# A change to a kernel

A Trainium2 kernel in Tile. Each change is traced through the code before it is run; then its result is given, and at the end why.

## The kernel

This version passes the check below.

~~~python
from contextlib import ExitStack
import concourse.bass as bass
import concourse.tile as tile
from concourse import mybir
from concourse.masks import make_identity
from concourse._compat import with_exitstack
F32 = mybir.dt.float32
AF = mybir.ActivationFunctionType
ALU = mybir.AluOpType
AX = mybir.AxisListType
P = 128
S = 32
Q = P // S
EPS = 1e-5
TINY = 1.1754944e-38
STRIDE = 26.010
PLACE = {
    "LD": -51.04, "ST0": -21.84, "A": 0.00, "R": 3.27, "P0": 4.29, "AP0": 6.24, "MX1": 7.17,
    "MX2": 11.19, "TX": 18.91, "QK0": 47.48, "QE0": 49.33, "QK1": 50.16, "QE1": 52.47,
    "QK2": 58.50, "QE2": 60.35, "QK3": 67.17, "QE3": 69.02, "V": 94.91, "SC": 98.41,
    "VE": 98.53, "M": 99.62, "SM1": 100.87, "SMS": 102.08, "EXP": 103.43, "SM2": 105.41,
    "SMN": 109.08, "MS1": 110.43, "MS2": 113.43, "TS": 121.70, "O": 134.56, "OE": 135.70,
    "C1": 136.41, "Y": 141.76, "Y1": 145.32, "P1": 146.97, "AP1": 148.29, "L": 149.66,
    "E": 155.93, "E1": 156.18, "EE": 157.55, "E2": 158.85, "BT": 160.42, "BE": 160.69,
    "GT": 161.59, "GE": 163.11, "U": 164.27, "U1": 167.89, "UE": 168.70, "U2": 169.45,
    "UP": 170.26, "U3": 172.86, "P2": 174.18, "AP2": 175.50, "NX": 179.26, "NE": 180.33,
    "C3": 180.33, "Z": 182.93, "Z1": 188.34, "P3": 190.02, "AP3": 191.34, "OUT": 195.06,
}
@with_exitstack
def kernel_body(
    ctx: ExitStack,
    tc: tile.TileContext,
    x: bass.AP,
    adj: bass.AP,
    b0: bass.AP,
    wq: bass.AP,
    bq: bass.AP,
    wk: bass.AP,
    bk: bass.AP,
    wv: bass.AP,
    bv: bass.AP,
    wo: bass.AP,
    bo: bass.AP,
    w2: bass.AP,
    a2: bass.AP,
    beta: bass.AP,
    w3: bass.AP,
    b3: bass.AP,
    out: bass.AP,
):
    nc = tc.nc
    B, N, D = x.shape
    H = 8
    HD = D // H
    C = D // P
    assert N == P and D == 512 and B % 2 == 0
    QK_SCALE = 1.0 / HD**0.5
    ALPHA = 0.2
    const = ctx.enter_context(tc.tile_pool(name="const", bufs=1))
    work = ctx.enter_context(tc.tile_pool(name="work", bufs=2))
    small = ctx.enter_context(tc.tile_pool(name="small", bufs=4))
    dram = ctx.enter_context(
        tc.tile_pool(name="dram", bufs=2, space=bass.MemoryType.DRAM)
    )
    psum = ctx.enter_context(
        tc.tile_pool(name="psum", bufs=2, space=bass.MemoryType.PSUM)
    )
    def mm_tile(name):
        return psum.tile([P, 512], F32, tag="mm", name=name, bufs=4)
    def tr_tile(name):
        return psum.tile([P, C, P], F32, tag="tr", name=name, bufs=2)
    def tiny(name, n, size=1):
        return small.tile([P, size], F32, tag=name, name=f"{name}_{n}")
    adj_sb = const.tile([P, P], F32, tag="adj", name="adj_sb")
    nc.sync.dma_start(out=adj_sb, in_=adj)
    b0_sb = const.tile([P, 1], F32, tag="b0", name="b0_sb")
    nc.scalar.dma_start(out=b0_sb, in_=b0.rearrange("(p o) -> p o", o=1))
    xg = {}
    def load(b):
        xg[b] = work.tile([P, D], F32, tag="xg", name=f"xg_{b}", bufs=4)
        nc.sync.dma_start(out=xg[b], in_=x[b])
    load(0)
    load(1)
    def weight(w, name):
        t = const.tile([P, C, D], F32, tag=name, name=name)
        nc.sync.dma_start(out=t, in_=w.rearrange("(c p) f -> p c f", p=P))
        return t
    def turned_weight(w, name):
        t = const.tile([P, C, D], F32, tag=name, name=name)
        v = w.rearrange("(q c s) f -> q s c f", q=Q, s=S)
        for q in range(Q):
            nc.sync.dma_start(out=t[q * S : (q + 1) * S], in_=v[q])
        return t
    def column(v, name):
        t = const.tile([P, C], F32, tag=name, name=name)
        nc.scalar.dma_start(out=t, in_=v.rearrange("(c p) -> p c", p=P))
        return t
    def row(v, offset, size, name, pool=const, tag=None):
        t = pool.tile([P, size], F32, tag=tag or name, name=name)
        nc.scalar.dma_start(
            out=t,
            in_=bass.AP(
                tensor=v.tensor, offset=v.offset + offset, ap=[[0, P], [1, size]]
            ),
        )
        return t
    wq_sb = turned_weight(wq, "wq_sb")
    wk_sb = turned_weight(wk, "wk_sb")
    wv_sb = turned_weight(wv, "wv_sb")
    wo_sb = weight(wo, "wo_sb")
    w2_sb = weight(w2, "w2_sb")
    w3_sb = weight(w3, "w3_sb")
    bq_sb = column(bq, "bq_sb")
    bk_sb = column(bk, "bk_sb")
    bv_sb = column(bv, "bv_sb")
    bo_bc = row(bo, 0, D, "bo_bc")
    a_bc = [row(a2, i * D, D, f"a{i}_bc", work, "junk") for i in range(2)]
    beta_c = row(beta, 0, 1, "beta_c")
    b3_bc = row(b3, 0, D, "b3_bc")
    ident = const.tile([P, P], F32, tag="ident", name="ident")
    make_identity(nc, ident)
    neg_half = const.tile([P, 1], F32, tag="neg_half", name="neg_half")
    nc.gpsimd.memset(neg_half, -0.5)
    beta_id = const.tile([P, P], F32, tag="beta_id", name="beta_id")
    def transposed(src, name):
        ps = tr_tile(f"ps_{name}")
        nc.tensor.transpose(ps[:, 0, :], src, ident)
        t = const.tile([P, P], F32, tag=name, name=name)
        nc.vector.tensor_copy(t, ps[:, 0, :])
        return t
    adjT = transposed(adj_sb, "adjT")
    mask = const.tile([P, P], F32, tag="mask", name="mask")
    naT = const.tile([P, P], F32, tag="naT", name="naT")
    wa_bc = [
        const.tile([P, D], F32, tag=f"wa{i}", name=f"wa{i}_bc") for i in range(2)
    ]
    def prepare_mask():
        nc.vector.tensor_scalar(mask, adj_sb, -1.0, 1.0, op0=ALU.mult, op1=ALU.add)
        nc.vector.tensor_scalar(mask, mask, -1e9, None, op0=ALU.mult)
    def prepare_norm():
        deg = tiny("deg", 0)
        nc.vector.tensor_reduce(deg, adj_sb, AX.X, ALU.add)
        pos = tiny("pos", 0)
        nc.vector.tensor_scalar(pos, deg, 0.0, None, op0=ALU.is_gt)
        dis = tiny("dis", 0)
        nc.vector.tensor_scalar(dis, deg, TINY, None, op0=ALU.max)
        nc.gpsimd.tensor_tensor(dis, dis, neg_half, ALU.pow)
        nc.vector.tensor_tensor(dis, dis, pos, ALU.mult)
        na = work.tile([P, P], F32, tag="e", name="na_rows")
        nc.vector.tensor_scalar(na, adj_sb, dis, None, op0=ALU.mult)
        ps = tr_tile("ps_naT")
        nc.tensor.transpose(ps[:, 0, :], na, ident)
        nc.vector.tensor_scalar(naT, ps[:, 0, :], dis, None, op0=ALU.mult)
    def prepare_row():
        ps = mm_tile("ps_bo")
        for k in range(C):
            nc.tensor.matmul(
                ps,
                lhsT=bv_sb[:, k : k + 1].to_broadcast([P, P]),
                rhs=wo_sb[:, k, :],
                start=(k == 0),
                stop=(k == C - 1),
            )
        nc.vector.tensor_tensor(bo_bc, ps, bo_bc, ALU.add)
    def prepare_logits():
        nc.vector.tensor_scalar(beta_id, ident, beta_c, None, op0=ALU.mult)
        for i in range(2):
            col = tiny(f"wa_col{i}", 0, C)
            for c in range(C):
                prod = work.tile([P, D], F32, tag="m", name=f"prod_{i}_{c}")
                nc.vector.scalar_tensor_tensor(
                    prod,
                    w2_sb[:, c, :],
                    1.0,
                    a_bc[i],
                    op0=ALU.mult,
                    op1=ALU.mult,
                    accum_out=col[:, c : c + 1],
                )
            ps = tr_tile(f"ps_wa{i}")
            for c in range(C):
                nc.tensor.transpose(
                    ps[:, c, :], col[:, c : c + 1].to_broadcast([P, P]), ident
                )
            nc.vector.tensor_copy(wa_bc[i], ps.rearrange("p c f -> p (c f)"))
    mean_var, scale_shift = {}, {}
    r0, x1, dx, xT, qT, kT, pqk = {}, {}, {}, {}, {}, {}, {}
    scores, probs, sums, dp, sT, v, oT = {}, {}, {}, {}, {}, {}, {}
    x2, s12, e, bT, gT, pu, m, x3, nx, o = ({} for _ in range(10))
    def stats(t, key):
        st = tiny("st", key, 6)
        nc.vector.bn_stats(st, t)
        mean_var[key] = tiny("mv", key, 2)
        nc.vector.bn_aggr(mean_var[key], st)
    def norm(key, shift=None):
        mv = mean_var.pop(key)
        rstd = tiny("rstd", key)
        nc.gpsimd.tensor_scalar(rstd, mv[:, 1:2], EPS, None, op0=ALU.add)
        nc.gpsimd.tensor_tensor(rstd, rstd, neg_half, ALU.pow)
        mean = mv[:, 0:1]
        if shift is not None:
            mean = tiny("mean", key)
            nc.gpsimd.tensor_scalar(
                mean, mv[:, 0:1], shift, shift, op0=ALU.add, op1=ALU.subtract
            )
        off = tiny("off", key)
        nc.gpsimd.tensor_scalar(off, mean, rstd, -1.0, op0=ALU.mult, op1=ALU.mult)
        scale_shift[key] = rstd, off
    def apply(dst, src, key):
        rstd, off = scale_shift.pop(key)
        nc.scalar.activation(dst, src, AF.Identity, bias=off, scale=rstd)
    def product(ps, lhs, w):
        for k in range(C):
            nc.tensor.matmul(
                ps, lhsT=lhs(k), rhs=w[:, k, :], start=(k == 0), stop=(k == C - 1)
            )
    def ST0(b):
        stats(xg[b], f"l0_{b}")
    def A(b):
        r0[b] = mm_tile(f"ps_a_{b}")
        nc.tensor.matmul(r0[b], lhsT=adjT, rhs=xg[b], start=True, stop=True)
    def R(b):
        ps = r0[b]
        r0[b] = tiny("r", b)
        nc.vector.tensor_reduce(r0[b], ps, AX.X, ALU.max)
        nc.vector.tensor_scalar(r0[b], r0[b], b0_sb, 0.0, op0=ALU.add, op1=ALU.max)
    def P0(b):
        norm(f"l0_{b}", r0.pop(b))
    def AP0(b):
        x1[b] = work.tile([P, D], F32, tag="x1", name=f"x1_{b}", bufs=8)
        apply(x1[b], xg.pop(b), f"l0_{b}")
    def MX1(b):
        dx[b] = dram.tile([P, D], F32, tag="dx", name=f"dx_{b}")
        nc.sync.dma_start(out=dx[b], in_=x1[b])
    def MX2(b):
        t = work.tile([P, Q, P], F32, tag="xB", name=f"xB_{b}")
        src = dx.pop(b)
        for j in range(Q):
            nc.sync.dma_start(
                out=t[j * S : (j + 1) * S],
                in_=src[:, j * P : (j + 1) * P].rearrange("(i s) f -> s i f", s=S),
            )
        dx[b] = t
    def C1(b):
        nc.gpsimd.tensor_tensor(x1[b], x1[b], bo_bc, ALU.add)
    def TX(b):
        if b % 2 == 0:
            xT[b] = work.tile([P, C, 2 * P], F32, tag="xT", name=f"xT_{b}", bufs=3)
            xT[b + 1] = xT[b]
        half = xT[b][:, :, (b % 2) * P : (b % 2 + 1) * P]
        nc.vector.transpose(
            half.rearrange("p c (q s) -> p q c s", s=S),
            dx.pop(b).rearrange("p q (c s) -> p q c s", s=S),
        )
    def QK(b, i):
        b0_ = b - b % 2
        if b % 2 == 0 and i == 0:
            for t, name in ((qT, "qT"), (kT, "kT")):
                t[b] = work.tile([P, C, 2 * P], F32, tag=name, name=f"{name}_{b}")
                t[b + 1] = t[b]
        c = 2 * (b % 2) + i // 2
        dst, w, bias = ((qT, wq_sb, bq_sb), (kT, wk_sb, bk_sb))[i % 2]
        ps = mm_tile(f"ps_qk{i}_{b}")[:, : 2 * P]
        for k in range(C):
            nc.tensor.matmul(
                ps,
                lhsT=w[:, k, c * P : (c + 1) * P],
                rhs=xT[b0_][:, k, :],
                start=(k == 0),
                stop=(k == C - 1),
            )
        pqk[b, i] = dst[b0_][:, c, :], ps, bias[:, c : c + 1]
    def QE(b, i):
        dst, ps, bias = pqk.pop((b, i))
        nc.scalar.activation(dst, ps, AF.Identity, bias=bias)
    def SC(b):
        cols = slice((b % 2) * P, (b % 2 + 1) * P)
        scores[b] = [
            psum.tile([P, H // 2, P], F32, tag="sc", name=f"ps_s_{b}_{par}")
            for par in range(2)
        ]
        for c in range(C):
            for par in range(2):
                rows = slice(par * HD, (par + 1) * HD)
                nc.tensor.matmul(
                    scores[b][par][:, c, :],
                    lhsT=qT[b][rows, c, cols],
                    rhs=kT[b][rows, c, cols],
                    start=True,
                    stop=True,
                )
        qT.pop(b), kT.pop(b)
    def V(b):
        ps = mm_tile(f"ps_v_{b}")
        t = xT.pop(b)
        cols = slice((b % 2) * P, (b % 2 + 1) * P)
        product(ps, lambda k: t[:, k, cols], wv_sb)
        v[b] = ps
    def VE(b):
        t = work.tile([P, D], F32, tag="v", name=f"v_{b}", bufs=3)
        nc.scalar.copy(t, v[b])
        v[b] = t
    def M(b):
        s = work.tile([P, H, P], F32, tag="s", name=f"s_{b}")
        for par, ps in enumerate(scores.pop(b)):
            nc.vector.scalar_tensor_tensor(
                s[:, par * C : (par + 1) * C, :],
                ps,
                QK_SCALE,
                mask[:, None, :].to_broadcast([P, C, P]),
                op0=ALU.mult,
                op1=ALU.add,
            )
        probs[b] = s
    def SM1(b):
        s = probs[b]
        mx = tiny("mx", b, H)
        nc.vector.tensor_reduce(mx, s, AX.X, ALU.max)
        sums[b] = mx
    def SMS(b):
        s, mx = probs[b], sums.pop(b)
        nc.vector.tensor_tensor(
            s, s, mx[:, :, None].to_broadcast([P, H, P]), ALU.subtract
        )
    def EXP(b):
        nc.scalar.activation(probs[b], probs[b], AF.Exp)
    def SM2(b):
        sm = tiny("sm", b, H)
        nc.vector.tensor_reduce(sm, probs[b], AX.X, ALU.add)
        nc.vector.reciprocal(sm, sm)
        sums[b] = sm
    def SMN(b):
        s, sm = probs.pop(b), sums.pop(b)
        t = work.tile([P, Q, H, S], F32, tag="sP", name=f"sP_{b}")
        nc.vector.tensor_tensor(
            t.rearrange("p q h s -> p h q s"),
            s.rearrange("p h (q s) -> p h q s", s=S),
            sm[:, :, None, None].to_broadcast([P, H, Q, S]),
            ALU.mult,
        )
        probs[b] = t
    def MS1(b):
        dp[b] = dram.tile([P, Q, H * S], F32, tag="dp", name=f"dp_{b}")
        nc.sync.dma_start(
            out=dp[b], in_=probs.pop(b).rearrange("p q h s -> p q (h s)")
        )
    def MS2(b):
        t = work.tile([P, Q, H, S], F32, tag="sB", name=f"sB_{b}")
        src = dp.pop(b)
        for j in range(Q):
            nc.sync.dma_start(
                out=t[j * S : (j + 1) * S].rearrange("p q h s -> p q (h s)"),
                in_=src[:, j, :].rearrange("(i s) f -> s i f", s=S),
            )
        dp[b] = t
    def TS(b):
        sT[b] = work.tile([P, H, P], F32, tag="sT", name=f"sT_{b}")
        nc.vector.transpose(
            sT[b].rearrange("p h (q s) -> p q h s", s=S), dp.pop(b)
        )
    def O(b):
        ps = tr_tile(f"ps_o_{b}")
        t, vb = sT.pop(b), v.pop(b)
        for c in range(C):
            for par in range(2):
                h = 2 * c + par
                nc.tensor.matmul(
                    ps[par * HD : (par + 1) * HD, c, :],
                    lhsT=vb[:, h * HD : (h + 1) * HD],
                    rhs=t[:, par * C + c, :],
                    start=True,
                    stop=True,
                )
        oT[b] = ps
    def evacuate(held, b, name):
        t = work.tile([P, C, P], F32, tag=name, name=f"{name}_{b}")
        nc.scalar.copy(t, held[b])
        held[b] = t
    def OE(b):
        evacuate(oT, b, "oT")
    def Y(b):
        ps = mm_tile(f"ps_y_{b}")
        t = oT.pop(b)
        product(ps, lambda k: t[:, k, :], wo_sb)
        x2[b] = ps
    def Y1(b):
        t = work.tile([P, D], F32, tag="x2", name=f"x2_{b}", bufs=3)
        nc.vector.tensor_tensor(t, x2[b], x1.pop(b), ALU.add)
        x2[b] = t
        stats(t, f"l1_{b}")
    def P1(b):
        norm(f"l1_{b}")
    def AP1(b):
        apply(x2[b], x2[b], f"l1_{b}")
    def L(b):
        s12[b] = tiny("s12", b, 2)
        junk = work.tile([P, D], F32, tag="junk", name=f"junk_{b}")
        for i in range(2):
            nc.vector.scalar_tensor_tensor(
                junk,
                x2[b],
                1.0,
                wa_bc[i],
                op0=ALU.mult,
                op1=ALU.mult,
                accum_out=s12[b][:, i : i + 1],
            )
    def E(b):
        ps = tr_tile(f"ps_e_{b}")
        nc.tensor.transpose(ps[:, 0, :], s12[b][:, 1:2].to_broadcast([P, P]), ident)
        e[b] = ps
    def E1(b):
        z = work.tile([P, P], F32, tag="z", name=f"z_{b}")
        nc.vector.tensor_scalar(z, e[b][:, 0, :], s12.pop(b)[:, 0:1], None, op0=ALU.add)
        t = work.tile([P, P], F32, tag="e", name=f"e_{b}")
        nc.vector.scalar_tensor_tensor(t, z, ALPHA, z, op0=ALU.mult, op1=ALU.max)
        nc.vector.tensor_tensor(t, t, adj_sb, ALU.mult)
        nmx = tiny("nmx", b)
        nc.vector.tensor_reduce(nmx, t, AX.X, ALU.max, negate=True)
        e[b] = t, nmx
    def EE(b):
        t, nmx = e[b]
        rs = tiny("rs", b)
        nc.scalar.activation(t, t, AF.Exp, bias=nmx, accum_out=rs)
        e[b] = t, rs
    def E2(b):
        t, rs = e[b]
        nc.vector.reciprocal(rs, rs)
        nc.vector.scalar_tensor_tensor(
            t, t, rs, beta_id, op0=ALU.mult, op1=ALU.add
        )
        e[b] = t
    def BT(b):
        ps = tr_tile(f"ps_bT_{b}")
        nc.tensor.transpose(ps[:, 0, :], e.pop(b), ident)
        bT[b] = ps
    def BE(b):
        t = work.tile([P, P], F32, tag="bT", name=f"bT_{b}")
        nc.scalar.copy(t, bT[b][:, 0, :])
        bT[b] = t
    def GT(b):
        ps = tr_tile(f"ps_gT_{b}")
        t = bT.pop(b)
        for c in range(C):
            nc.tensor.matmul(
                ps[:, c, :],
                lhsT=x2[b][:, c * P : (c + 1) * P],
                rhs=t,
                start=True,
                stop=True,
            )
        gT[b] = ps
    def GE(b):
        evacuate(gT, b, "gT")
    def U(b):
        pu[b] = mm_tile(f"ps_u_{b}")
        t = gT.pop(b)
        product(pu[b], lambda k: t[:, k, :], w2_sb)
    def U1(b):
        m[b] = work.tile([P, D], F32, tag="m", name=f"m_{b}")
        nc.vector.tensor_scalar(m[b], pu[b], 0.0, None, op0=ALU.min)
    def UE(b):
        nc.scalar.activation(m[b], m[b], AF.Exp)
    def U2(b):
        x3[b] = work.tile([P, D], F32, tag="x3", name=f"x3_{b}", bufs=3)
        nc.vector.scalar_tensor_tensor(
            x3[b], m.pop(b), -1.0, pu.pop(b), op0=ALU.add, op1=ALU.max
        )
    def UP(b):
        nc.gpsimd.tensor_tensor(x3[b], x3[b], x2.pop(b), ALU.add)
    def U3(b):
        stats(x3[b], f"l2_{b}")
    def P2(b):
        norm(f"l2_{b}")
    def AP2(b):
        apply(x3[b], x3[b], f"l2_{b}")
    def NX(b):
        ps = tr_tile(f"ps_nx_{b}")
        for c in range(C):
            nc.tensor.matmul(
                ps[:, c, :],
                lhsT=x3[b][:, c * P : (c + 1) * P],
                rhs=naT,
                start=True,
                stop=True,
            )
        nx[b] = ps
    def NE(b):
        evacuate(nx, b, "nx")
    def C3(b):
        nc.gpsimd.tensor_tensor(x3[b], x3[b], b3_bc, ALU.add)
    def Z(b):
        ps = mm_tile(f"ps_z_{b}")
        t = nx.pop(b)
        product(ps, lambda k: t[:, k, :], w3_sb)
        o[b] = ps
    def Z1(b):
        t = work.tile([P, D], F32, tag="o", name=f"o_{b}", bufs=3)
        nc.vector.tensor_tensor(t, o[b], x3.pop(b), ALU.add)
        o[b] = t
        stats(t, f"l3_{b}")
    def P3(b):
        norm(f"l3_{b}")
    def AP3(b):
        apply(o[b], o[b], f"l3_{b}")
    def OUT(b):
        nc.sync.dma_start(out=out[b], in_=o.pop(b))
    steps = {f.__name__: f for f in (
        ST0, A, R, P0, AP0, MX1, MX2, C1, TX, SC, V, VE, M, SM1, SMS, EXP, SM2, SMN, MS1, MS2, TS,
        O, OE, Y, Y1, P1, AP1, L, E, E1, EE, E2, BT, BE, GT, GE, U, U1, UE, U2, UP, U3,
        P2, AP2, NX, NE, C3, Z, Z1, P3, AP3, OUT,
    )}
    for i in range(4):
        steps[f"QK{i}"] = lambda b, i=i: QK(b, i)
        steps[f"QE{i}"] = lambda b, i=i: QE(b, i)
    steps["LD"] = lambda b: load(b) if b >= 2 else None
    order = sorted(
        (b * STRIDE + PLACE[name], name, b) for name in steps for b in range(B)
    )
    order = [
        (PLACE["A"] + 0.5 * STRIDE, "mask", None),
        (PLACE["V"] + 0.5, "row", None),
        (PLACE["L"] - STRIDE, "logits", None),
        (PLACE["NX"] - STRIDE, "norm", None),
        *order,
    ]
    steps["mask"] = lambda _: prepare_mask()
    steps["row"] = lambda _: prepare_row()
    steps["logits"] = lambda _: prepare_logits()
    steps["norm"] = lambda _: prepare_norm()
    with tc.manual_schedule():
        for _, name, b in sorted(order, key=lambda z: z[0]):
            steps[name](b)
_INS = [
    "x",
    "adj",
    "L0_gnn_b",
    "L1_gnn_Wq",
    "L1_gnn_bq",
    "L1_gnn_Wk",
    "L1_gnn_bk",
    "L1_gnn_Wv",
    "L1_gnn_bv",
    "L1_gnn_Wo",
    "L1_gnn_bo",
    "L2_gnn_W",
    "L2_gnn_a",
    "L2_gnn_beta",
    "L3_gnn_weight",
    "L3_gnn_bias",
]
def kernel(**inputs):
    import numpy as np
    import concourse.bacc as bacc
    from concourse.bass_utils import run_bass_kernel_spmd
    nc = bacc.Bacc("TRN2", target_bir_lowering=False, num_devices=1)
    arrays, args = {}, []
    for name in _INS:
        a = np.ascontiguousarray(inputs[name])
        arrays[f"in_{name}"] = a
        args.append(
            nc.dram_tensor(
                f"in_{name}", a.shape, mybir.dt.from_np(a.dtype), kind="ExternalInput"
            ).ap()
        )
    shape = tuple(inputs["x"].shape)
    args.append(nc.dram_tensor("out_x", shape, F32, kind="ExternalOutput").ap())
    with tile.TileContext(nc) as tc:
        kernel_body(tc, *args)
    r = run_bass_kernel_spmd(nc, [arrays], core_ids=[0])
    return r.results[0]["out_x"]
~~~

## The check

Each version is built for the chip and then run in the instruction-level simulator with its race detector on. The run must end, and the outputs must be finite and agree with the reference within bounds. A version can fail by a data race, a semaphore race, a deadlock, NaN or inf, wrong values, a read of memory that it has not written, or a refusal by the build. The simulator fills memory that was never written with NaN and refuses most reads of bytes that still belong to an earlier tile. Tile gives a tile its slot at its first write; tiles of one tag take their slots in the order in which the code first writes them, while other ready work may be reordered; a deadlock over slots is found when the kernel is built.

## Change 1, to the kernel above

~~~diff
--- before.py
+++ after.py
@@ -13,19 +13,160 @@
 Q = P // S
 EPS = 1e-5
 TINY = 1.1754944e-38
-STRIDE = 26.010
-PLACE = {
-    "LD": -51.04, "ST0": -21.84, "A": 0.00, "R": 3.27, "P0": 4.29, "AP0": 6.24, "MX1": 7.17,
-    "MX2": 11.19, "TX": 18.91, "QK0": 47.48, "QE0": 49.33, "QK1": 50.16, "QE1": 52.47,
-    "QK2": 58.50, "QE2": 60.35, "QK3": 67.17, "QE3": 69.02, "V": 94.91, "SC": 98.41,
-    "VE": 98.53, "M": 99.62, "SM1": 100.87, "SMS": 102.08, "EXP": 103.43, "SM2": 105.41,
-    "SMN": 109.08, "MS1": 110.43, "MS2": 113.43, "TS": 121.70, "O": 134.56, "OE": 135.70,
-    "C1": 136.41, "Y": 141.76, "Y1": 145.32, "P1": 146.97, "AP1": 148.29, "L": 149.66,
-    "E": 155.93, "E1": 156.18, "EE": 157.55, "E2": 158.85, "BT": 160.42, "BE": 160.69,
-    "GT": 161.59, "GE": 163.11, "U": 164.27, "U1": 167.89, "UE": 168.70, "U2": 169.45,
-    "UP": 170.26, "U3": 172.86, "P2": 174.18, "AP2": 175.50, "NX": 179.26, "NE": 180.33,
-    "C3": 180.33, "Z": 182.93, "Z1": 188.34, "P3": 190.02, "AP3": 191.34, "OUT": 195.06,
+SIGNAL = 0.12
+class Step:
+    def __init__(self, engine, cost, *after, takes=(), soon=0.0, batches=None):
+        self.engine, self.cost, self.after = engine, cost, after
+        self.takes, self.soon = dict(takes), soon
+        self.batches = batches or (lambda b: True)
+    def buffers(self, b):
+        return {p: r for p, r in self.takes.items() if b % 2 == 0 or p not in PAIRS}
+    def others(self, name, b):
+        if name.endswith("+"):
+            return [(name[:-1], b), (name[:-1], b ^ 1)]
+        if name.endswith("-1"):
+            return [(name[:-2], b - 1)]
+        if name.endswith("-2"):
+            return [(name[:-2], b - 2)]
+        if name.endswith("@"):
+            return [(name[:-1], 0)]
+        return [(name, b)]
+def list_order(steps, rank, pools, n):
+    todo = {(s, b) for s in steps for b in range(n) if steps[s].batches(b)}
+    missing, users, ready = {}, {}, {}
+    for k in todo:
+        missing[k] = set()
+        ready[k] = 0.0
+    for s, b in todo:
+        for a in steps[s].after:
+            a, late = a if isinstance(a, tuple) else (a, 0.0)
+            for k in steps[s].others(a, b):
+                if k in todo:
+                    missing[s, b].add(k)
+                    users.setdefault(k, []).append(((s, b), late))
+    can = {k for k in todo if not missing[k]}
+    free, ends, taken, order = {}, {}, {p: [] for p in pools}, []
+    while todo:
+        best = None
+        for k in can:
+            s = steps[k[0]]
+            t = max(ready[k], free.get(s.engine, 0.0))
+            for p in s.buffers(k[1]):
+                if len(taken[p]) >= pools[p]:
+                    for r in taken[p][-pools[p]]:
+                        t = max(t, ends.get(r, 1e9) + SIGNAL)
+            if t >= 1e9:
+                continue
+            key = (t, rank(*k) if s.engine == "PE" else ready[k] - s.soon, k)
+            if best is None or key < best:
+                best = key
+        t, _, k = best
+        s = steps[k[0]]
+        order.append((t, *k))
+        ends[k] = free[s.engine] = t + s.cost
+        todo.discard(k)
+        can.discard(k)
+        for p, readers in s.buffers(k[1]).items():
+            taken[p].append([r for a in readers for r in s.others(a, k[1])])
+        for u, late in users.get(k, ()):
+            same = steps[u[0]].engine == s.engine and not late
+            ready[u] = max(ready[u], ends[k] + late + (0.0 if same else SIGNAL))
+            missing[u].discard(k)
+            if not missing[u]:
+                can.add(u)
+    return order
+def even(b):
+    return b % 2 == 0
+def first(b):
+    return b == 0
+POOLS = {
+    "mm": 4, "tr": 2, "sc": 1, "xg": 5, "x1": 8, "xB": 2, "xT": 3, "qT": 2, "v": 3, "s": 2,
+    "sP": 2, "sB": 2, "sT": 2, "oT": 2, "x2": 3, "z": 2, "e": 2, "bT": 2, "gT": 2, "m": 2,
+    "x3": 3, "nx": 2, "o": 3, "dx": 2, "dp": 2,
 }
+PAIRS = ("xT", "qT")
+STEPS = {
+    "MASK": Step("DVE", 0.5, "R", batches=first),
+    "WV": Step("ACT", 1.8, "QE0", batches=first),
+    "WO": Step("ACT", 0.5, "WV", batches=first),
+    "W2": Step("ACT", 1.8, "WO", batches=first),
+    "W3": Step("ACT", 1.0, "W2", batches=first),
+    "ROW": Step("PE", 3.5, ("WO", 12.0), takes={"mm": ("ROW1",)}, batches=first),
+    "ROW1": Step("DVE", 0.7, "ROW", batches=first),
+    "LOG": Step("DVE", 5.7, ("W2", 17.0), batches=first),
+    "LOG1a": Step("PE", 0.45, "LOG", takes={"tr": ("LOG2a",)}, batches=first),
+    "LOG1b": Step("PE", 0.45, "LOG", takes={"tr": ("LOG2b",)}, batches=first),
+    "LOG2a": Step("DVE", 0.65, "LOG1a", batches=first),
+    "LOG2b": Step("DVE", 0.65, "LOG1b", batches=first),
+    "NORM": Step("DVE", 1.2, "MASK", batches=first),
+    "NORM1": Step("PE", 0.2, "NORM", takes={"tr": ("NORM2",)}, batches=first),
+    "NORM2": Step("DVE", 0.3, "NORM1", batches=first),
+    "LD": Step("SP", 0.4, "LD-1", takes={"xg": ("A", "ST0", "AP0")}),
+    "ST0": Step("DVE", 0.87, ("LD", 3.1)),
+    "A": Step("PE", 0.86, ("LD", 3.1), "A-1", takes={"mm": ("R",)}),
+    "R": Step("DVE", 0.9, "A"),
+    "P0": Step("POOL", 1.5, "ST0", "R"),
+    "AP0": Step("ACT", 0.81, "P0", takes={"x1": ("Y1",)}),
+    "MX1": Step("SP", 0.4, "AP0", takes={"dx": ("MX2",)}),
+    "MX2": Step("SP", 1.8, ("MX1", 2.1), takes={"xB": ("TX",)}),
+    "C1": Step("POOL", 1.3, ("MX2", 2.0), "ROW1@"),
+    "TX": Step("DVE", 0.7, ("MX2", 2.9), "TX-1"),
+    "SC": Step("PE", 1.09, "QE0+", "QE1+", "QE2+", "QE3+", takes={"sc": ("M",)}),
+    "V": Step("PE", 3.45, "TX+", ("WV@", 7.0), takes={"mm": ("VE",)}),
+    "VE": Step("ACT", 0.57, "V", takes={"v": ("O",)}),
+    "M": Step("DVE", 1.25, "SC", "MASK@", takes={"s": ("SMN",)}),
+    "SM1": Step("DVE", 1.21, "M"),
+    "SMS": Step("DVE", 1.23, "SM1"),
+    "EXP": Step("ACT", 1.06, "SMS"),
+    "SM2": Step("DVE", 1.42, "EXP"),
+    "SMN": Step("DVE", 1.23, "SM2", takes={"sP": ("MS1",)}),
+    "MS1": Step("SP", 0.4, "SMN", takes={"dp": ("MS2",)}),
+    "MS2": Step("SP", 1.8, ("MS1", 2.7), takes={"sB": ("TS",)}),
+    "TS": Step("DVE", 1.25, ("MS2", 3.8), takes={"sT": ("O",)}),
+    "O": Step("PE", 1.02, "TS", "VE", takes={"tr": ("OE",)}),
+    "OE": Step("ACT", 0.59, "O", takes={"oT": ("Y",)}),
+    "Y": Step("PE", 3.45, "OE", ("WO@", 9.0), takes={"mm": ("Y1",)}),
+    "Y1": Step("DVE", 1.53, "Y", "C1", takes={"x2": ("UP",)}, soon=20),
+    "P1": Step("POOL", 1.2, "Y1", soon=20),
+    "AP1": Step("ACT", 0.81, "P1", soon=20),
+    "L": Step("DVE", 1.54, "AP1", "LOG2a@", "LOG2b@", soon=20),
+    "E": Step("PE", 0.14, "L", takes={"tr": ("E1",)}),
+    "E1": Step("DVE", 1.25, "E", takes={"z": (), "e": ("BT",)}, soon=20),
+    "EE": Step("ACT", 0.58, "E1", soon=20),
+    "E2": Step("DVE", 0.48, "EE", soon=20),
+    "BT": Step("PE", 0.2, "E2", takes={"tr": ("BE",)}),
+    "BE": Step("ACT", 0.27, "BT", takes={"bT": ("GT",)}, soon=20),
+    "GT": Step("PE", 1.0, "BE", takes={"tr": ("GE",)}),
+    "GE": Step("ACT", 0.59, "GT", takes={"gT": ("U",)}, soon=20),
+    "U": Step("PE", 3.45, "GE", ("W2@", 12.0), takes={"mm": ("U2",)}),
+    "U1": Step("DVE", 0.69, "U", takes={"m": ("U2",)}, soon=20),
+    "UE": Step("ACT", 0.63, "U1", soon=20),
+    "U2": Step("DVE", 0.69, "UE", takes={"x3": ("Z1",)}, soon=20),
+    "UP": Step("POOL", 1.26, "U2", soon=20),
+    "U3": Step("DVE", 0.87, "UP", soon=20),
+    "P2": Step("POOL", 1.2, "U3", soon=20),
+    "AP2": Step("ACT", 0.81, "P2", soon=20),
+    "NX": Step("PE", 0.92, "AP2", "NORM2@", takes={"tr": ("NE",)}),
+    "NE": Step("ACT", 0.59, "NX", takes={"nx": ("Z",)}, soon=20),
+    "C3": Step("POOL", 1.5, "NX"),
+    "Z": Step("PE", 3.45, "NE", ("W3@", 17.0), takes={"mm": ("Z1",)}),
+    "Z1": Step("DVE", 1.56, "Z", "C3", takes={"o": ("OUT",)}),
+    "P3": Step("POOL", 1.2, "Z1"),
+    "AP3": Step("ACT", 0.81, "P3"),
+    "OUT": Step("SP", 0.4, "AP3"),
+}
+STEPS["TX"].takes = {"xT": ("V+", "QK0+", "QK1+", "QK2+", "QK3+")}
+STEPS["QK0"] = Step("PE", 1.73, "TX+", takes={"mm": ("QE0",), "qT": ("SC+",)})
+for i in (1, 2, 3):
+    STEPS[f"QK{i}"] = Step("PE", 1.73, "TX+", f"QK{i-1}", takes={"mm": (f"QE{i}",)})
+for i in range(4):
+    STEPS[f"QE{i}"] = Step("ACT", 0.47, f"QK{i}")
+ROW = "Y QK3 V SC QK0 NX QK1 E A Z BT O GT QK2 U".split()
+LAG = dict(Y=6, QK3=3, V=4, SC=4, QK0=2, NX=7, QK1=2, E=6, A=0, Z=7, BT=6, O=5, GT=6, QK2=2, U=6)
+def rank(name, b):
+    if name not in LAG:
+        return -1.0
+    return b + LAG[name] + ROW.index(name) / len(ROW)
 @with_exitstack
 def kernel_body(
     ctx: ExitStack,
@@ -76,21 +217,21 @@
     b0_sb = const.tile([P, 1], F32, tag="b0", name="b0_sb")
     nc.scalar.dma_start(out=b0_sb, in_=b0.rearrange("(p o) -> p o", o=1))
     xg = {}
-    def load(b):
-        xg[b] = work.tile([P, D], F32, tag="xg", name=f"xg_{b}", bufs=4)
+    def LD(b):
+        xg[b] = work.tile([P, D], F32, tag="xg", name=f"xg_{b}", bufs=POOLS["xg"])
         nc.sync.dma_start(out=xg[b], in_=x[b])
-    load(0)
-    load(1)
     def weight(w, name):
         t = const.tile([P, C, D], F32, tag=name, name=name)
-        nc.sync.dma_start(out=t, in_=w.rearrange("(c p) f -> p c f", p=P))
-        return t
+        return t, lambda: nc.scalar.dma_start(
+            out=t, in_=w.rearrange("(c p) f -> p c f", p=P)
+        )
     def turned_weight(w, name):
         t = const.tile([P, C, D], F32, tag=name, name=name)
         v = w.rearrange("(q c s) f -> q s c f", q=Q, s=S)
-        for q in range(Q):
-            nc.sync.dma_start(out=t[q * S : (q + 1) * S], in_=v[q])
-        return t
+        def fetch():
+            for q in range(Q):
+                nc.scalar.dma_start(out=t[q * S : (q + 1) * S], in_=v[q])
+        return t, fetch
     def column(v, name):
         t = const.tile([P, C], F32, tag=name, name=name)
         nc.scalar.dma_start(out=t, in_=v.rearrange("(c p) -> p c", p=P))
@@ -104,19 +245,28 @@
             ),
         )
         return t
-    wq_sb = turned_weight(wq, "wq_sb")
-    wk_sb = turned_weight(wk, "wk_sb")
-    wv_sb = turned_weight(wv, "wv_sb")
-    wo_sb = weight(wo, "wo_sb")
-    w2_sb = weight(w2, "w2_sb")
-    w3_sb = weight(w3, "w3_sb")
+    wq_sb, fetch_q = turned_weight(wq, "wq_sb")
+    wk_sb, fetch_k = turned_weight(wk, "wk_sb")
+    wv_sb, fetch_v = turned_weight(wv, "wv_sb")
+    wo_sb, fetch_o = weight(wo, "wo_sb")
+    w2_sb, fetch_2 = weight(w2, "w2_sb")
+    w3_sb, fetch_3 = weight(w3, "w3_sb")
+    fetch_q()
+    fetch_k()
     bq_sb = column(bq, "bq_sb")
     bk_sb = column(bk, "bk_sb")
-    bv_sb = column(bv, "bv_sb")
-    bo_bc = row(bo, 0, D, "bo_bc")
-    a_bc = [row(a2, i * D, D, f"a{i}_bc", work, "junk") for i in range(2)]
-    beta_c = row(beta, 0, 1, "beta_c")
-    b3_bc = row(b3, 0, D, "b3_bc")
+    rows = {}
+    def WO():
+        fetch_o()
+        rows["bv"] = column(bv, "bv_sb")
+        rows["bo"] = row(bo, 0, D, "bo_bc")
+    def W2():
+        fetch_2()
+        rows["a"] = [row(a2, i * D, D, f"a{i}_bc", work, "junk") for i in range(2)]
+        rows["beta"] = row(beta, 0, 1, "beta_c")
+    def W3():
+        fetch_3()
+        rows["b3"] = row(b3, 0, D, "b3_bc")
     ident = const.tile([P, P], F32, tag="ident", name="ident")
     make_identity(nc, ident)
     neg_half = const.tile([P, 1], F32, tag="neg_half", name="neg_half")
@@ -134,10 +284,11 @@
     wa_bc = [
         const.tile([P, D], F32, tag=f"wa{i}", name=f"wa{i}_bc") for i in range(2)
     ]
-    def prepare_mask():
+    prep = {}
+    def MASK():
         nc.vector.tensor_scalar(mask, adj_sb, -1.0, 1.0, op0=ALU.mult, op1=ALU.add)
         nc.vector.tensor_scalar(mask, mask, -1e9, None, op0=ALU.mult)
-    def prepare_norm():
+    def NORM():
         deg = tiny("deg", 0)
         nc.vector.tensor_reduce(deg, adj_sb, AX.X, ALU.add)
         pos = tiny("pos", 0)
@@ -148,41 +299,52 @@
         nc.vector.tensor_tensor(dis, dis, pos, ALU.mult)
         na = work.tile([P, P], F32, tag="e", name="na_rows")
         nc.vector.tensor_scalar(na, adj_sb, dis, None, op0=ALU.mult)
-        ps = tr_tile("ps_naT")
-        nc.tensor.transpose(ps[:, 0, :], na, ident)
-        nc.vector.tensor_scalar(naT, ps[:, 0, :], dis, None, op0=ALU.mult)
-    def prepare_row():
+        prep["na"] = na, dis
+    def NORM1():
+        prep["ps_na"] = tr_tile("ps_naT")
+        nc.tensor.transpose(prep["ps_na"][:, 0, :], prep["na"][0], ident)
+    def NORM2():
+        nc.vector.tensor_scalar(
+            naT, prep["ps_na"][:, 0, :], prep["na"][1], None, op0=ALU.mult
+        )
+    def ROW():
         ps = mm_tile("ps_bo")
         for k in range(C):
             nc.tensor.matmul(
                 ps,
-                lhsT=bv_sb[:, k : k + 1].to_broadcast([P, P]),
+                lhsT=rows["bv"][:, k : k + 1].to_broadcast([P, P]),
                 rhs=wo_sb[:, k, :],
                 start=(k == 0),
                 stop=(k == C - 1),
             )
-        nc.vector.tensor_tensor(bo_bc, ps, bo_bc, ALU.add)
-    def prepare_logits():
-        nc.vector.tensor_scalar(beta_id, ident, beta_c, None, op0=ALU.mult)
+        prep["bo"] = ps
+    def ROW1():
+        nc.vector.tensor_tensor(rows["bo"], prep["bo"], rows["bo"], ALU.add)
+    def LOG():
+        nc.vector.tensor_scalar(beta_id, ident, rows["beta"], None, op0=ALU.mult)
         for i in range(2):
-            col = tiny(f"wa_col{i}", 0, C)
+            col = prep[i] = tiny(f"wa_col{i}", 0, C)
             for c in range(C):
                 prod = work.tile([P, D], F32, tag="m", name=f"prod_{i}_{c}")
                 nc.vector.scalar_tensor_tensor(
                     prod,
                     w2_sb[:, c, :],
                     1.0,
-                    a_bc[i],
+                    rows["a"][i],
                     op0=ALU.mult,
                     op1=ALU.mult,
                     accum_out=col[:, c : c + 1],
                 )
-            ps = tr_tile(f"ps_wa{i}")
-            for c in range(C):
-                nc.tensor.transpose(
-                    ps[:, c, :], col[:, c : c + 1].to_broadcast([P, P]), ident
-                )
-            nc.vector.tensor_copy(wa_bc[i], ps.rearrange("p c f -> p (c f)"))
+    def LOG1(i):
+        ps = prep["wa", i] = tr_tile(f"ps_wa{i}")
+        for c in range(C):
+            nc.tensor.transpose(
+                ps[:, c, :], prep[i][:, c : c + 1].to_broadcast([P, P]), ident
+            )
+    def LOG2(i):
+        nc.vector.tensor_copy(
+            wa_bc[i], prep["wa", i].rearrange("p c f -> p (c f)")
+        )
     mean_var, scale_shift = {}, {}
     r0, x1, dx, xT, qT, kT, pqk = {}, {}, {}, {}, {}, {}, {}
     scores, probs, sums, dp, sT, v, oT = {}, {}, {}, {}, {}, {}, {}
@@ -227,7 +389,7 @@
     def P0(b):
         norm(f"l0_{b}", r0.pop(b))
     def AP0(b):
-        x1[b] = work.tile([P, D], F32, tag="x1", name=f"x1_{b}", bufs=8)
+        x1[b] = work.tile([P, D], F32, tag="x1", name=f"x1_{b}", bufs=POOLS["x1"])
         apply(x1[b], xg.pop(b), f"l0_{b}")
     def MX1(b):
         dx[b] = dram.tile([P, D], F32, tag="dx", name=f"dx_{b}")
@@ -242,7 +404,7 @@
             )
         dx[b] = t
     def C1(b):
-        nc.gpsimd.tensor_tensor(x1[b], x1[b], bo_bc, ALU.add)
+        nc.gpsimd.tensor_tensor(x1[b], x1[b], rows["bo"], ALU.add)
     def TX(b):
         if b % 2 == 0:
             xT[b] = work.tile([P, C, 2 * P], F32, tag="xT", name=f"xT_{b}", bufs=3)
@@ -384,7 +546,7 @@
         product(ps, lambda k: t[:, k, :], wo_sb)
         x2[b] = ps
     def Y1(b):
-        t = work.tile([P, D], F32, tag="x2", name=f"x2_{b}", bufs=3)
+        t = work.tile([P, D], F32, tag="x2", name=f"x2_{b}", bufs=POOLS["x2"])
         nc.vector.tensor_tensor(t, x2[b], x1.pop(b), ALU.add)
         x2[b] = t
         stats(t, f"l1_{b}")
@@ -462,7 +624,7 @@
     def UE(b):
         nc.scalar.activation(m[b], m[b], AF.Exp)
     def U2(b):
-        x3[b] = work.tile([P, D], F32, tag="x3", name=f"x3_{b}", bufs=3)
+        x3[b] = work.tile([P, D], F32, tag="x3", name=f"x3_{b}", bufs=POOLS["x3"])
         nc.vector.scalar_tensor_tensor(
             x3[b], m.pop(b), -1.0, pu.pop(b), op0=ALU.add, op1=ALU.max
         )
@@ -488,7 +650,7 @@
     def NE(b):
         evacuate(nx, b, "nx")
     def C3(b):
-        nc.gpsimd.tensor_tensor(x3[b], x3[b], b3_bc, ALU.add)
+        nc.gpsimd.tensor_tensor(x3[b], x3[b], rows["b3"], ALU.add)
     def Z(b):
         ps = mm_tile(f"ps_z_{b}")
         t = nx.pop(b)
@@ -505,32 +667,23 @@
         apply(o[b], o[b], f"l3_{b}")
     def OUT(b):
         nc.sync.dma_start(out=out[b], in_=o.pop(b))
-    steps = {f.__name__: f for f in (
-        ST0, A, R, P0, AP0, MX1, MX2, C1, TX, SC, V, VE, M, SM1, SMS, EXP, SM2, SMN, MS1, MS2, TS,
-        O, OE, Y, Y1, P1, AP1, L, E, E1, EE, E2, BT, BE, GT, GE, U, U1, UE, U2, UP, U3,
-        P2, AP2, NX, NE, C3, Z, Z1, P3, AP3, OUT,
+    do = {f.__name__: f for f in (
+        LD, ST0, A, R, P0, AP0, MX1, MX2, C1, TX, SC, V, VE, M, SM1, SMS, EXP, SM2, SMN, MS1,
+        MS2, TS, O, OE, Y, Y1, P1, AP1, L, E, E1, EE, E2, BT, BE, GT, GE, U, U1, UE, U2, UP,
+        U3, P2, AP2, NX, NE, C3, Z, Z1, P3, AP3, OUT,
     )}
     for i in range(4):
-        steps[f"QK{i}"] = lambda b, i=i: QK(b, i)
-        steps[f"QE{i}"] = lambda b, i=i: QE(b, i)
-    steps["LD"] = lambda b: load(b) if b >= 2 else None
-    order = sorted(
-        (b * STRIDE + PLACE[name], name, b) for name in steps for b in range(B)
-    )
-    order = [
-        (PLACE["A"] + 0.5 * STRIDE, "mask", None),
-        (PLACE["V"] + 0.5, "row", None),
-        (PLACE["L"] - STRIDE, "logits", None),
-        (PLACE["NX"] - STRIDE, "norm", None),
-        *order,
-    ]
-    steps["mask"] = lambda _: prepare_mask()
-    steps["row"] = lambda _: prepare_row()
-    steps["logits"] = lambda _: prepare_logits()
-    steps["norm"] = lambda _: prepare_norm()
+        do[f"QK{i}"] = lambda b, i=i: QK(b, i)
+        do[f"QE{i}"] = lambda b, i=i: QE(b, i)
+    do["WV"] = lambda b: fetch_v()
+    for f in (MASK, NORM, NORM1, NORM2, WO, W2, W3, ROW, ROW1, LOG):
+        do[f.__name__] = lambda b, f=f: f()
+    for i in range(2):
+        do[f"LOG1{'ab'[i]}"] = lambda b, i=i: LOG1(i)
+        do[f"LOG2{'ab'[i]}"] = lambda b, i=i: LOG2(i)
     with tc.manual_schedule():
-        for _, name, b in sorted(order, key=lambda z: z[0]):
-            steps[name](b)
+        for _, name, b in list_order(STEPS, rank, POOLS, B):
+            do[name](b)
 _INS = [
     "x",
     "adj",
~~~

### Trace

1. The hunks in order.
 - The header replaces `STRIDE`/`PLACE` by `Step`, `list_order`, `POOLS`, `STEPS`, `ROW`, `LAG` and `rank`. The emission order of every step now comes from a modelled list schedule.
 - `load` becomes step `LD`; tag `xg` goes from 4 to 5 buffers, and the two early loads go.
 - Weights move to `nc.scalar` DMAs. wv, wo, w2 and w3 become the steps `WV`, `WO`, `W2`, `W3`; bv, bo, a2, beta and b3 move into `rows`.
 - The preparations are split: `MASK`, `NORM`/`NORM1`/`NORM2`, `ROW`/`ROW1`, `LOG`/`LOG1`/`LOG2` (tags `e`, `tr`, `mm`, `m`, `junk`).
 - `x1` 8, `x2` 3 and `x3` 3 take their counts from `POOLS`, unchanged.
 - `C1` and `C3` read `rows`. The driver becomes `for _, name, b in list_order(...)`.
 - `small` with `bufs=4` and `tiny` are untouched.

2. Is `list_order` sound as a topological order? `others` maps "TX+" to both batches of a pair, "LD-1" to batch b-1, and "MASK@" to batch 0. Keys outside `todo` are dropped, so `LD(0)` starts. A taken pool blocks while a reader has no entry in `ends` (1e9, then `continue`). Each step is emitted after its `after` set and after the readers of the modelled slot it reuses. That closes order for whatever is listed; unlisted things need their own check.

3. Who writes the moved names before their first read? `rows["bv"]` and `rows["bo"]`: `WO`, before `ROW` (`("WO", 12.0)`). `rows["a"]` and `rows["beta"]`: `W2`, before `LOG`. `rows["b3"]`: `W3`, which `C3` does not list. `W3` follows `W2` on ACT, ready at once, while `NX(0)` lies behind `L(0)`, which waits for `LOG`, at least 17 later than `W2`. `wv_sb`: `V` lists `WV@`. `wq_sb` and `wk_sb` are fetched up front. All are written first.

4. PSUM: `mm` 4 + `tr` 2 + `sc` 2 tiles of 2 KiB make the 8 banks. `sc: 1` in `POOLS` counts pairs of tiles, matching the two tiles of `SC`. `NORM1`, `LOG1a`, `LOG1b` and `ROW` all register their slots, and the tile of `adjT` is evacuated before the list begins. This closes.

5. Uses of shared SBUF tags that `STEPS` does not register: `na_rows` takes an `e` slot, read only by `NORM1`, long before `E1(1)`. The `prod` tiles in `m` have no later reader, and `a_bc` in `junk` is last read in `LOG`, before any `L`. SBUF growth is one 2 KiB `xg` buffer per partition, which is small.

6. Does `QK(b, i)` for odd b find `qT[b0_]` and `xT[b0_]`? `QK0(odd)` lists only `TX+`. The rank gives `QK0(0)` 2.27, `QK0(1)` 3.27, `QK3(1)` 4.07 and `V(0)` 4.13, so V pops `xT[0]` after the pair's QK steps. The exception is a `QK0(even)` held by `qT`, whose release `SC(b-3)` has rank b+1.2, about two periods before `QK0(b+1)`. No failure appears here on the expected times.

7. The remaining buffers are `small` tags at 4 each, and none stands in `POOLS`. `stats` writes `mean_var[key] = tiny("mv", key, 2)`; the tag is "mv" for l0, l1, l2 and l3 alike. `norm` is its last reader. Can five be live in emission order?

8. First trips. `LD(0..4)` end at 0.4 to 2.0, so `ST0(0..4)` become ready from 3.62 in steps of 0.4. DVE order by time, then ready: ST0(0) 3.62, ST0(1) 4.49, ST0(2) 5.36, R(0) 6.23, ST0(3) 7.13. `P0(0)` is emitted at 7.25, then ST0(4) at 8.00. The fifth `mv` therefore reuses slot 0 after a reader already emitted. Startup closes: PE has nothing else to do and runs A as it arrives.

9. Middle trips. `ST0` needs only `("LD", 3.1)`; `P0` needs `R`, hence `A` on PE. `LD(b+5)` is released by `A(b)`, `ST0(b)` and `AP0(b)`. After A(b): R 0.9, P0 1.5, AP0 0.81, LD 0.4, latency 3.1, plus signals, so ST0(b+5) is ready roughly 8 µs after A(b). DVE work per batch sums to about 18.7, so it has room to take it.

10. When does `A(b+1)` come? PE work per batch: A 0.86, four QK 6.92, SC 1.09, V, Y, U, Z 13.8, O 1.02, E and BT 0.34, GT 1.0, NX 0.92: about 26. PE breaks ties by rank, and A(b+1) has rank b+1+8/15, one period after A(b). From about 22 µs PE has a backlog: pairs 0 to 2 alone hold 24 QK steps, and rank puts QK0(4) at 6.27 against A(8) at 8.53. Hence successive A steps lie near 26 µs apart once PE is full, against 8 µs for ST0(b+5).

11. So ST0(b+1) to ST0(b+5), five `mv` tiles, are emitted before P0(b+1). With four slots, the `mv` of ST0(b+5) waits for the release of an earlier one. The l0 holders are released by P0(b+1) onward, each needing its R on DVE. Kept in printed DVE order, R(b+1) stands behind the waiting `bn_aggr`: a cycle.

12. Could reordering let R(b+1) and P0(b+1) pass? In the 18 µs between ST0(b+5) and A(b+1), steady state also emits `Y1`, `U3` and `Z1` of older batches. Their `mv` tiles come after that of ST0(b+5) in the tag, and their `P1`, `P2`, `P3` write `rstd` before P0(b+1) does. Tiles of a tag are first written in code order, so `rstd` of P0(b+1) waits for `rstd` of P1, which waits for its `mv`, which waits for the `mv` of ST0(b+5), which waits for P0(b+1). The cycle stays closed.

13. If PE had idle time instead, A would run early. Then `x1` (8) would hold AP0 while P0 ran ahead over five `xg` tiles, leaving five `rstd` and `off` tiles for four slots. That route also strains `small`, though it need not close a cycle alone. The old order ran ST0 at -21.84 and P0 at 4.29, 26.13 apart with stride 26.01, so about two l0 tiles were live.

14. The size of B is not printed. With B of 8 or less, the A steps largely fit before PE fills, and the cycle might not form. Depths such as `x1` 8 and lags up to 7 suggest a longer run. The other places close, so the expected first failure is a slot deadlock over `mv`, met while the kernel is built.

Verdict before the run: it deadlocks (chance of passing: 15 in 100).

### Result

The version deadlocked.

~~~text
DeadlockException: Deadlock detected!
Tile mv_l1_2_924 (needed by I-925, InstBNStatsAggregate from kernel.py::356) is waiting for a slot of tag 'mv' of pool 'small' (bufs=4); all of that tag's slots are held by mv_l0_11_396, mv_l0_12_431, mv_l0_13_788, mv_l0_14_890.
If the tiles on a line above must be live at the same time, raise bufs= for their tag or give some of them another tag.
  line 721, in kernel: with tile.TileContext(nc) as tc:
~~~

## Trying a fix

Steps 7 and 11 found this fault: `mv` serves four layers with `bufs=4`. The message's holders, `mv_l0_11` to `mv_l0_14`, await their `P0`, while the waiting tile is `mv_l1_2`, a `Y1` tile. `xg` admits five l0 tiles; `x2`, `x3` and `o` admit three each, so fourteen can live.

~~~diff
--- before.py
+++ after.py
@@ -211,6 +211,7 @@
     def tr_tile(name):
         return psum.tile([P, C, P], F32, tag="tr", name=name, bufs=2)
-    def tiny(name, n, size=1):
-        return small.tile([P, size], F32, tag=name, name=f"{name}_{n}")
+    norm_bufs = sum(POOLS[p] for p in ("xg", "x2", "x3", "o"))
+    def tiny(name, n, size=1, bufs=4):
+        return small.tile([P, size], F32, tag=name, name=f"{name}_{n}", bufs=bufs)
     adj_sb = const.tile([P, P], F32, tag="adj", name="adj_sb")
     nc.sync.dma_start(out=adj_sb, in_=adj)
@@ -353,9 +354,9 @@
         st = tiny("st", key, 6)
         nc.vector.bn_stats(st, t)
-        mean_var[key] = tiny("mv", key, 2)
+        mean_var[key] = tiny("mv", key, 2, bufs=norm_bufs)
         nc.vector.bn_aggr(mean_var[key], st)
     def norm(key, shift=None):
         mv = mean_var.pop(key)
-        rstd = tiny("rstd", key)
+        rstd = tiny("rstd", key, bufs=norm_bufs)
         nc.gpsimd.tensor_scalar(rstd, mv[:, 1:2], EPS, None, op0=ALU.add)
         nc.gpsimd.tensor_tensor(rstd, rstd, neg_half, ALU.pow)
@@ -366,5 +367,5 @@
                 mean, mv[:, 0:1], shift, shift, op0=ALU.add, op1=ALU.subtract
             )
-        off = tiny("off", key)
+        off = tiny("off", key, bufs=norm_bufs)
         nc.gpsimd.tensor_scalar(off, mean, rstd, -1.0, op0=ALU.mult, op1=ALU.mult)
         scale_shift[key] = rstd, off
@@ -384,5 +385,5 @@
     def R(b):
         ps = r0[b]
-        r0[b] = tiny("r", b)
+        r0[b] = tiny("r", b, bufs=POOLS["xg"])
         nc.vector.tensor_reduce(r0[b], ps, AX.X, ALU.max)
         nc.vector.tensor_scalar(r0[b], r0[b], b0_sb, 0.0, op0=ALU.add, op1=ALU.max)
~~~

`list_order` emits `ST0(b+5)` after `AP0(b)`, hence after `P0(b)`, and its x2, x3 and o pools bound the other layers alike. Fourteen slots therefore cover `mv`, `rstd` and `off`; five cover `r`. The 31 added slots hold at most 8 bytes each per partition before padding, beside roughly 199 KiB of tiles, so space should suffice. The step order is unchanged. A slot conflict in another tag, hidden so far, is the main remaining risk. Chance of passing: 86 in 100.

The patched version passed the check.

The run confirms that the larger counts remove the slot deadlock and that the added slots fit; the patched version was not run on a chip. For the check this is a cure: `list_order` and its emission order stay as they were, and only a little SBUF is given up. Fourteen is a bound from the pools, not a measured need. No run tested the `rstd`, `off` and `r` counts alone, so their need is not proven.

## Why change 1 failed

The deciding rule is that tiles of one tag share its `bufs` slots, as the check and the message state: a computed order is sound if it counts them or if there are slots for all that it leaves live; otherwise a write that waits for a slot can close a cycle. Before the change `PLACE` set `ST0` at -21.84 and `P0` at 4.29 with `STRIDE` 26.010, so about two l0 tiles were live. Which edge closed the cycle, R behind the blocked `bn_aggr` on DVE or `rstd` in tag order, the message does not name.

On a chip. The build stops while the instructions are being ordered, so no program exists and nothing reaches a chip.

The trace in hindsight. Step 7 decided it: an uncounted `mv` tag of four slots. The failure also needs `ST0` to run ahead of `P0`, as steps 9 to 11 expect. Step 9 is false from b = 8 on in "ST0(b+5) is ready roughly 8 µs after A(b)", and step 10 reuses that figure: `AP0(b)` also takes an `x1` slot, which the list frees only at `Y1(b-8)`. So `AP0(10)`, `LD(15)` and `ST0(15)` are emitted after `Y1(2)`, and the four l0 tiles of batches 11 to 14 are enough to block `Y1(2)`. Step 11 is false in the tile that blocks: "the `mv` of ST0(b+5) waits". Four l0 tiles hold the slots, and the waiting tile comes from `Y1(2)`. Step 12 is false in the same place: its chain ends in "the `mv` of ST0(b+5), which waits for P0(b+1)", but the message shows no l0 tile waiting for a slot. The result settles the doubt of step 14: B is at least 16, since batch 14 exists and the kernel asserts that B is even. Step 13's other route, over `rstd` and `off`, is not what the message names; the patched version gives both tags more slots too.

To carry over. When a fixed emission order is replaced by a computed list schedule, check that every tag with limited slots, small statistics tiles included, is counted by the scheduler or has slots for all the tiles that the order leaves live, especially one tag shared by several stages. The number that the counted pools allow to live is a safe bound, which can be more than is needed.
